# A change to a kernel

A Trainium2 kernel in raw Bass. Each change is traced through the code before it is run; then its result is given, and at the end why.

## The inputs

From the reference program:

~~~python
kernel_name = 'mk_flamingo_gated_d1_seqx_r4_b667d5'
~~~

The reference program's inputs, by name, type and shape:

~~~text
x: float32 [4, 512, 256]
ctx_1024: float32 [4, 1601, 256]
itok_BxS_0_511: int32 [4, 512]
g_xattn: float32 [1]
g_ffn: float32 [1]
L0_xattn_Wq: float32 [256, 256]
L0_xattn_Wkv: float32 [512, 256]
L0_xattn_Wo: float32 [256, 256]
L0_ffn_gate_w: float32 [8, 256]
L0_ffn_w1: float32 [8, 256, 1024]
L0_ffn_b1: float32 [8, 1024]
L0_ffn_w2: float32 [8, 1024, 256]
L0_ffn_b2: float32 [8, 256]
~~~

## The kernel

This version passes the check below. Parts that the changes do not touch are left out, as marked.

~~~python
import itertools
from contextlib import ExitStack, nullcontext
import concourse.bass as bass
from concourse import mybir
P = 128
F32 = mybir.dt.float32
F16 = mybir.dt.float16
BF16 = mybir.dt.bfloat16
I32 = mybir.dt.int32
U8 = mybir.dt.uint8
U32 = mybir.dt.uint32
ALU = mybir.AluOpType
ACT = mybir.ActivationFunctionType
AX_X = mybir.AxisListType.X
HEADS, WIN, TOP_K = 16, 4, 2
EPS = 1e-5
MASKED = -3.0e38
X_SCALE, W_SCALE, H_SCALE = 64.0, 64.0, 4.0
W_UNSCALE = 1.0 / (H_SCALE * W_SCALE) / W_SCALE
def flamingo_layer(nc, x, ctx_in, seg, g_xattn, g_ffn, Wq, Wkv, Wo, gate_w, w1, b1, w2, b2, out):
    B, S, D = x.shape
    CTX = ctx_in.shape[1]
    E, _, F = w1.shape
    T = B * S // P
    TPB = S // P
    HD = D // HEADS
    KC = D // P
    FC = F // P
    HALF = P // 2
    N_FULL = (B * S * TOP_K + E * (HALF - 1)) // P
    SURE = (B * S * TOP_K - E * HALF) // P
    PAIRS = E // 2
    NL = N_FULL + PAIRS
    JOBS = []
    for f in range(N_FULL):
        JOBS.append((False, f))
        if f % 5 == 1 and 5 < f < 22:
            JOBS.append((True, f // 5 - 1))
    NT, ALWAYS = len(JOBS), SURE + PAIRS
    EVEN = [SURE // E + (r < SURE % E) for r in range(E)]
    FIRST_AT = [sum(EVEN[0:r]) for r in range(E)]
    assert NT == NL and JOBS.index((True, PAIRS - 1)) == ALWAYS - 7 and JOBS[ALWAYS] == (False, SURE)
    N_TOK = B * S
    CHUNKS = CTX // P
    CTX_ROWS = CTX + WIN - 1
    SLOTS, HOME = 8, 4
    LATE = T - 4
    SEEN = T - 5
    UNITS = 4 * E
    NONE_AT, TWO_AT = [q for q in range(NT) if JOBS[q][0]], (4, 9, 11, 15, 17, 22)
    SPLITS, split = {}, 4
    for q in range(UNITS - 7):
        SPLITS[q] = list(range(split, split + (0 if q in NONE_AT else 2 if q in TWO_AT else 1)))
        split += len(SPLITS[q])
    assert [u for q in SPLITS for u in SPLITS[q]] == list(range(4, UNITS))
    UC = KC * F // 2
    assert TPB == 4 and KC == 2 and FC == 8 and T == 16 and UNITS == 2 * T and D == 256 and N_FULL == 35 and SURE == 28
    XD = D + E
    xd = nc.dram_tensor("tokens_split", (N_TOK, XD), F32).ap()
    kv_near = [nc.dram_tensor(f"near_rows_{b}", (P, 2 * D), F32).ap() for b in range(B)]
    kv_all = nc.dram_tensor("all_rows", (B * CTX_ROWS, 2 * D), F32).ap()
    x_v = x.rearrange("b (t p) d -> p (b t) d", p=P)
    seg_tiles = seg.rearrange("b (t p) -> (b t) p", p=P)
    ctx_rows = ctx_in.rearrange("b s d -> (b s) d")
# ... lines 65 to 71 left out
    with ExitStack() as ctx:
        def sb(name, shape, dt):
            return ctx.enter_context(nc.sbuf_tensor(name, shape, dt))
        def sem(name):
            return ctx.enter_context(nc.semaphore(name))
# ... lines 77 to 79 left out
        WT = sb("WT", [P, 2, KC, D], F32)
# ... lines 81 to 155 left out
        def over(i, *dims, spare=spare):
            names = " ".join("abc"[:len(dims)])
            n = 1
            for d in dims:
                n *= d
            return spare[:, i:i + n].rearrange(f"p ({names}) -> p {names}", **dict(zip("abc", dims)))
# ... lines 162 to 205 left out
        e_new = sb("e_new", [E, N_FULL], F16)
        e_half = sb("e_half", [E, E], F16)
        valid = over(1828, NL)
        l_pad = over(1696, NL)
        l_tile = over(1408, 3 * N_FULL)
        h_pad = over(1520, PAIRS)
        slot_odd = sb("slot_odd", [HALF, PAIRS], I32)
        slot_row = over(1740, NL).bitcast(I32)
        slot_w = over(1784, NL + PAIRS)
        tile_e = over(1872, N_FULL).bitcast(I32)
        tile_p = over(1908, N_FULL).bitcast(I32)
        tiles_i = sb("tiles_i", [P, 1], I32)
        sel0_16 = sel0.bitcast(F16)
        xg = [sel0[:, XD * i:XD * i + XD] for i in range(4)]
        xg16 = [g[:, 0:D].bitcast(F16) for g in xg]
        xT = [sel0_16[:, 2176 + 512 * i:2688 + 512 * i].rearrange("p (a c) -> p a c", a=4) for i in range(3)]
        y_sb = [sel3[:, 256 * i:256 * i + 256] for i in range(4)]
        y_low = [xn[:, i, :] for i in range(2)]
        y_turn = [xn[:, i, :].rearrange("p (j r) -> p j r", j=KC) for i in range(2)]
        h32 = [sel1[:, 1024 * i:1024 * i + 1024] for i in range(2)]
        kv16 = sel2.bitcast(F16)
        h_hi = [kv16[:, 1024 * i:1024 * i + 1024] for i in range(2)]
        h_lo = [kv16[:, 2048 + 1024 * i:3072 + 1024 * i] for i in range(2)]
        h_both = [kv16.rearrange("p (a x) -> p a x", a=2)[:, :, 1024 * i:1024 * i + 1024] for i in range(2)]
        ps = ctx.enter_context(nc.psum_tensor("ps", [P, 8, 512], F32))
# ... lines 231 to 252 left out
        ps_y = [ps[:, 5, :], ps[:, 6, :]]
        names = """unused x_in0 x_in1 x_in2 x_in3 seg_in wkv_in ctx_in0 ctx_in1 wraw_in small_in w_in0 w_in1 consts cast_consts
            seg_f seg_top_ok seg_top_ps segt_ps segt_ok seg_max_ok seg_flag win_ok
            wkvT_ps wkvT_ok0 wkvT_ok1 ctxT_ps ctxT_ok kv_ps kv_ok kv_out0 kv_out1 kv_out2 kv_out3
            wT_ps wT_ok small_ps small_T gates_t b2_in
            g_ctx g_ctxT_ps g_ctxT g_kv_ps g_kv g_stored
            stats1 aggr1 var1 rstd1_ok shift1_ok xn_ok xnT_ps xnT_ok q_ps sel_in0 sel_in1 sel_in2 sel_in3 sel_in4 sel_in5 sel_in6 sel_in7
            kprod scored masked topped shifted exped summed inverted prob_ok v_ok v_ok_dve aT_ps aT_ok o_ps
            x1_ok squared stats2 aggr2 var2_ok rstd2_ok shift2_ok x2_ok x2_last x2hi_ok xsplit_ok xd_out0 xd_out1 xd_out2 x2T_ps x2T_ok logit_ps logit_ok
            w_hi_ok w_lo_ok out_in
            rt shifts_ok rt_exp comb_ok rt_ps row_ps row_ok pad_hot_ok pad_ps pad_ok span_ps span_ok from_ps from_ok prev_ok tables list_ps tile_ps tile_ok prev_ps comb_in
            half_tables rows_ps
            slot_w_ok gathered0 gathered1 gathered2 gathered3 xT_ps xT_ok xT_in0 xT_in1 xT_in2 h_ps silu_ok hhi_ok hlo_ok y_half y_ps y_low_ok y_sum_ok y_ok scattered out_done""".split()
        s = {n: sem(n) for n in names}
        block = ctx.enter_context(nc.Block(no_gpsimd_drain=True))
        def wait(eng, name, value):
            if not isinstance(value, int) or value > 0:
                eng.wait_ge(s[name], value)
        def slot(u):
            c = u % SLOTS
            if c < HOME:
                return sel[:, c, :, :]
            spot = 16 + 2 * (c - HOME)
            return w_parts[:, spot:spot + 2, :, :].rearrange("p u a c -> p (u a c)").bitcast(F32)\
                .rearrange("p (j c) -> p j c", j=WIN)
        def tiles_in(t, *lags):
            return [0 <= t + lag < T for lag in lags]
        def expert_steps(step, lead, lag):
            for q in range(-lead, NT + lag):
                step(q, q % 4, lambda d: 0 <= q + d < NT)
        def turned_at(u):
            return ps_x2T[:, 0:256] if u < LATE else ps[:, 2 * (u % 2), 0:256]
        def logits_at(u):
            return ps_logit[:, 0:E] if u < LATE or u % 2 else ps[:, 1, 0:E]
        def x2T_at(u):
            return x2T[:, :, :] if u < LATE else late_x2T[:, u % 2, :, :]
        def split_at(u):
            return xsplit[:, u % 3, :] if u < T - 3 else late_split[:, u - T + 3, :]
        def norm_call(u):
            return u // 2 if u < LATE else u - LATE // 2
        def inverse(some):
            return r_rs[:, some].rearrange("p (t o) -> p t o", o=1).to_broadcast([P, some.stop - some.start, E])
        def is_pair(q):
            return JOBS[q][0]
        def list_column(q):
            pair, n = JOBS[q]
            return N_FULL + n if pair else n
        def weight_column(q, i):
            return list_column(q) + i * PAIRS
        def scatters_ahead(q):
            return q + sum(pair for pair, _ in JOBS[0:max(q, 0)])
        def rows_of_half(i):
            return slice(HALF * i, HALF * i + HALF)
        def tile_count(eng):
            return eng.value_load(tiles_i[0:1, 0:1], min_val=SURE, max_val=N_FULL)
        def filled(eng, tiles, q):
            return eng.If(tiles > JOBS[q][1]) if q >= ALWAYS else nullcontext()
        def expert_at(eng, q):
            n = JOBS[q][1]
            return eng.value_load(tile_e[0:1, n:n + 1], min_val=0, max_val=E - 1)
        def pair_registers(eng, name):
            return [eng.alloc_register(f"{name}_{i}") for i in range(2)]
        def experts_in_pair(eng, registers, q):
            rank = 2 * JOBS[q][1]
            eng.reg_load(registers, order_i[0:1, rank + 1:rank + 3])
            return [eng.snap(r, min_val=1, max_val=E) - 1 for r in registers]
        def turned(eng, q):
            if q < 2:
                eng.wait_ge(s["xT_ok"], q + 1)
            else:
                eng.wait_ge(s[f"xT_in{q % 3}"], (q + 1) // 3 * 16)
        def at(v):
            return slice(v, v + 1) if isinstance(v, int) else bass.ds(v, 1)
        def spread_mid(ap, n):
            return ap.rearrange("p (o c) -> p o c", o=1).to_broadcast([P, n, ap.shape[1]])
        def place(v):
            return w_parts[:, at(v), :, :].rearrange("p u a c -> p (u a c)").bitcast(F32)
        def part(v, a):
            return w_parts[:, at(v), a, :].rearrange("p u c -> p (u c)")
        def unit_places(eng, places, u):
            rank, j = u // 4, u % 4
            if j == 0:
                registers = pair_registers(eng, f"unit_{rank}") if rank == 0 else places[2]
                eng.reg_load(registers, order_i[0:1, rank:rank + 2])
                places[:] = [eng.snap(registers[0], min_val=1, max_val=E) if rank else 0,
                             eng.snap(registers[1], min_val=1, max_val=E), registers]
            before_, own, _ = places
            return own * 4 + (j - 2), before_ * 4 + j if j < 2 else own * 4 + (j - 4)
        def flag(eng):
            eng.wait_ge(s["seg_flag"], 1)
            return eng.value_load(general_i[0:1, 0:1], min_val=0, max_val=1)
        def weights_in(eng, t):
            e, k = t // 2, t % 2
            rows = (w1_rows, w2_rows)[k]
            n = (D, F)[k]
            dst = w_parts[:, 2 * t + 2:2 * t + 4, :, :].rearrange("p u a c -> p (u a c)").bitcast(F32)\
                .rearrange("p (k n) -> p k n", k=n // P)
            eng.dma_start(dst, rows[e * n:e * n + n, :].rearrange("(k p) n -> p k n", p=P)).then_inc(s[f"w_in{k}"], 16)
        @block.sync
        def _(sp):
# ... lines 353 to 357 left out
            def tokens_in(b):
                sp.dma_start(xs[:, TPB * b:TPB * b + TPB, :], x_v[:, TPB * b:TPB * b + TPB, :]).then_inc(s[f"x_in{b}"], 16)
            sp.wait_ge(s["wkv_in"], 16)
            tokens_in(2)
            def chunk(n, done, src, dst):
                sp.dma_start(ctx_g, ctx_rows[bass.ds(src, P), :]).then_inc(s["g_ctx"], 16)
                sp.wait_ge(s["g_kv"], n + 1)
                sp.dma_start(kv_all[bass.ds(dst, P), :], kv_g).then_inc(s["g_stored"], 16)
                wait(sp, "g_stored", done * 16 + 16)
                sp.sem_inc(s["unused"], 1)
# ... lines 368 to 378 left out
                    sp.sem_inc(s["unused"], 1)
# ... lines 380 to 412 left out
            sp.dma_start(b2_rows, b2.rearrange("(o e) n -> o (e n)", o=1).to_broadcast([P, E * D])).then_inc(s["b2_in"], 16)
            sp.wait_ge(s["rt"], RT_LIST)
            tiles = tile_count(sp)
            def tokens_turned(q):
                with filled(sp, tiles, q):
                    sp.wait_ge(s[f"gathered{q % 4}"], 16 * (q // 4 + 1))
                    wait(sp, "h_ps", q * 2 - 4)
                    sp.dma_start(xT[q % 3], xg16[q % 4], transpose=True).then_inc(s[f"xT_in{q % 3}"], 16)
            for q in range(2, NT):
                tokens_turned(q)
            for n in range(3):
                sp.wait_ge(s[f"xd_out{n}"], 16 * ((T - n + 2) // 3))
            sp.wait_ge(s["comb_in"], 32)
            sp.wait_ge(s["out_in"], 16 * T)
            wait(sp, "scattered", tiles * 16 + E * 16)
            sp.sem_inc(s["unused"], 1)
        @block.gpsimd
        def _(pool):
            pool.memset(ident[:, :], 0.0).then_inc(s["consts"], 1)
            pool.memset(not_ahead[:, :], 0.0).then_inc(s["consts"], 1)
            pool.memset(ones16[:, :], 1.0).then_inc(s["consts"], 1)
            pool.memset(half[:, :], -0.5).then_inc(s["consts"], 1)
            pool.memset(r_go[:, :, :], 1.0).then_inc(s["consts"], 1)
            pool.memset(far_ahead[:, :], -1.0).then_inc(s["consts"], 1)
            pool.wait_ge(s["consts"], 6)
            pool.affine_select(out=ident[:, :], in_=ident[:, :], compare_op=ALU.not_equal, fill=1.0, base=0,
                               pattern=[[-1, P]], channel_multiplier=1).then_inc(s["consts"], 1)
# ... lines 440 to 449 left out
            def first_norms(n, some):
                pool.wait_ge(s["aggr1"], some.stop)
                pool.tensor_scalar(rstd1[:, some], mv1[:, some, 1], EPS, None, ALU.add).then_inc(s["var1"], 1)
                pool.wait_ge(s["var1"], 2 * n - 1)
                pool.tensor_tensor(rstd1[:, some], rstd1[:, some], half[:, some], ALU.pow).then_inc(s["rstd1_ok"], 1)
                pool.wait_ge(s["rstd1_ok"], n)
                pool.tensor_tensor(shift1[:, some], mv1[:, some, 0], rstd1[:, some], ALU.mult).then_inc(s["var1"], 1)
                pool.wait_ge(s["var1"], 2 * n)
                pool.tensor_scalar(shift1[:, some], shift1[:, some], -1.0, None, ALU.mult).then_inc(s["shift1_ok"], 1)
            first_norms(1, slice(0, TPB))
            pool.wait_ge(s["win_ok"], 1)
# ... lines 461 to 463 left out
            def values(u):
                pool.wait_ge(s["prob_ok"], u + 1)
                v = slot(u)[:, :, D:2 * D].rearrange("p j (h d) -> p j h d", d=HD)
                pr = prob[:, u % 2, :, :].rearrange("p j (h o) -> p j h o", o=1).to_broadcast([P, WIN, HEADS, HD])
                pool.tensor_tensor(v, v, pr, ALU.mult).then_inc(s["v_ok"], 1)
# ... lines 469 to 503 left out
            def remainder(u):
                pool.wait_ge(s["x2hi_ok"], u + 1)
                pool.tensor_tensor(split_at(u)[:, D:2 * D], x2[:, u % 2, :], split_at(u)[:, 0:D], ALU.subtract)\
                    .then_inc(s["xsplit_ok"], 1)
            def shifts(some, found):
                pool.wait_ge(s["rt"], found)
                first = r_m8[:, some, 0:1].to_broadcast([P, some.stop - some.start, E])
                pool.tensor_tensor(r_tmp[:, some, :], logit[:, some, :], first, ALU.subtract).then_inc(s["shifts_ok"], 1)
# ... lines 512 to 539 left out
            pool.wait_ge(s["rt_exp"], 2)
            pool.wait_ge(s["rt"], RT_CUM)
            late = slice(SEEN, T)
            pool.tensor_scalar(r_p[:, late, :], r_ex[:, late, :], gate2[:, 0:1], None, ALU.mult).then_inc(s["comb_ok"], 1)
            pool.wait_ge(s["comb_ok"], 1)
            pool.tensor_tensor(r_p[:, late, :], r_p[:, late, :], r_m16[:, late, :], ALU.mult).then_inc(s["comb_ok"], 1)
            pool.wait_ge(s["rt"], RT_INVERSE)
            pool.wait_ge(s["comb_ok"], 2)
            pool.tensor_tensor(r_comb[:, late, :], r_p[:, late, :], inverse(late), ALU.mult).then_inc(s["comb_ok"], 1)
            for n in range(3):
                pool.wait_ge(s[f"xd_out{n}"], 16 * ((T - n + 2) // 3))
            pool.wait_ge(s["comb_in"], 32)
            pool.wait_ge(s["rt"], RT_SLOT)
            tiles = []
            def tokens_gathered(q):
                if q == JOBS.index((True, 0)):
                    pool.wait_ge(s["rt"], RT_HALF)
                wait(pool, "slot_w_ok", q - 3)
                pool.indirect_dma_start(xg[q % 4], None, xd,
                                        bass.IndirectOffsetOnAxis(slot_row[:, at(list_column(q))], 0))\
                    .then_inc(s[f"gathered{q % 4}"], 16)
            def scattered_to(q, rows, column, n):
                wait(pool, "scattered", n * 16)
                pool.wait_ge(s["y_ok"], q + 1)
                pool.indirect_dma_start(out_rows, bass.IndirectOffsetOnAxis(column, 0), y_sb[q % 4][rows, :], None,
                                        compute_op=ALU.add).then_inc(s["scattered"], 16)
            for q in range(4):
                tokens_gathered(q)
            pool.wait_ge(s["rt"], RT_LIST)
            tiles = tile_count(pool)
            pair_of = pair_registers(pool, "pool_pair")
            def moe(q, k, live):
                if live(1):
                    with filled(pool, tiles, q + 1):
                        column = list_column(q + 1)
                        if is_pair(q + 1):
                            e = experts_in_pair(pool, pair_of, q + 1)
                            turned(pool, q + 1)
                            for i in range(2):
                                product = pool.tensor_tensor(slot_w[:, at(weight_column(q + 1, i))],
                                                             xg[(k + 1) % 4][:, bass.ds(e[i] + D, 1)],
                                                             valid[:, at(column)], ALU.mult)
                            product.then_inc(s["slot_w_ok"], 1)
                        else:
                            e = expert_at(pool, q + 1)
                            turned(pool, q + 1)
                            pool.tensor_tensor(slot_w[:, at(column)], xg[(k + 1) % 4][:, bass.ds(e + D, 1)],
                                               valid[:, at(column)], ALU.mult).then_inc(s["slot_w_ok"], 1)
                if live(5):
                    with filled(pool, tiles, q + 5):
                        tokens_gathered(q + 5)
                if live(-2) and is_pair(q - 2):
                    scattered_to(q - 2, slice(HALF, P), slot_odd[:, at(JOBS[q - 2][1])], scatters_ahead(q - 2) + 1)
                if live(-1):
                    if q == 1:
                        pool.wait_ge(s["out_in"], 16 * T)
                    with filled(pool, tiles, q - 1):
                        rows = slice(0, HALF if is_pair(q - 1) else P)
                        scattered_to(q - 1, rows, slot_row[rows, at(list_column(q - 1))], scatters_ahead(q - 1))
            expert_steps(moe, 1, 1)
            wait(pool, "scattered", tiles * 16 + E * 16)
            pool.sem_inc(s["unused"], 1)
        @block.scalar
        def _(act):
            act.dma_start(ctx0[:, 0, :], ctx_first[:, 0, :]).then_inc(s["ctx_in0"], 16)
            act.dma_start(xs[:, 0:TPB, :], x_v[:, 0:TPB, :]).then_inc(s["x_in0"], 16)
            act.dma_start(xs[:, TPB:2 * TPB, :], x_v[:, TPB:2 * TPB, :]).then_inc(s["x_in1"], 16)
            act.dma_start(gates[:, 0:1], g_xattn.rearrange("(o n) -> o n", o=1).to_broadcast([P, 1]))\
                .then_inc(s["small_in"], 16)
            act.dma_start(gates[:, 1:2], g_ffn.rearrange("(o n) -> o n", o=1).to_broadcast([P, 1]))\
                .then_inc(s["small_in"], 16)
            act.dma_start(b1_raw, b1.rearrange("e (c p) -> (e c) p", p=P)).then_inc(s["small_in"], 16)
            act.dma_start(b2_raw, b2.rearrange("e (c p) -> (e c) p", p=P)).then_inc(s["small_in"], 16)
# ... lines 613 to 619 left out
            def chunk(n):
                act.wait_ge(s["g_ctxT_ps"], n + 1)
                act.activation(ctxT_g.rearrange("p k c -> p (k c)"), ps[:, 6, 0:256], ACT.Copy).then_inc(s["g_ctxT"], 1)
                act.wait_ge(s["g_kv_ps"], n + 1)
                act.activation(kv_g, ps[:, 5, :], ACT.Copy).then_inc(s["g_kv"], 1)
# ... lines 625 to 627 left out
            def keys_values(b):
                act.wait_ge(s["kv_ps"], b + 1)
                act.activation(kv_sb[:, b, :], kv_bank[b], ACT.Copy).then_inc(s["kv_ok"], 1)
            keys_values(0)
            def first_x(u):
                act.wait_ge(s["shift1_ok"], 1 if u < TPB else 2)
                wait(act, "xnT_ps", u - 1)
                wait(act, "squared", u - 5)
                act.activation(xn[:, u % 2, :], xs[:, u, :], ACT.Identity, scale=rstd1[:, u:u + 1],
                               bias=shift1[:, u:u + 1]).then_inc(s["xn_ok"], 1)
            def first_turned(u):
                act.wait_ge(s["xnT_ps"], u + 1)
                wait(act, "q_ps", u)
                act.activation(xnT[:, :, :].rearrange("p k c -> p (k c)"), ps_t[:, 0:256], ACT.Copy)\
                    .then_inc(s["xnT_ok"], 1)
            def exponentials(t):
                act.wait_ge(s["shifted"], t + 1)
                act.activation(weight[t % 2].rearrange("p j h -> p (j h)"),
                               score[t % 2].rearrange("p j h -> p (j h)"), ACT.Exp,
                               scale=float(HD) ** -0.5).then_inc(s["exped"], 1)
            def attended(u):
                act.wait_ge(s["aT_ps"], u + 1)
                wait(act, "o_ps", u)
                act.activation(aT[:, :, :].rearrange("p k c -> p (k c)"), ps_a[:, 0:256], ACT.Copy)\
                    .then_inc(s["aT_ok"], 1)
            def squares(u):
                n = u % 2
                act.wait_ge(s["x1_ok"], u + 1)
                act.wait_ge(s["xnT_ps"], min(u + 5, T))
                act.activation(xn[:, n, :], xs[:, u, :], ACT.Square, scale=-float(D), bias=mv2[:, u % 4, 0:1],
                               accum_out=mv2[:, u % 4, 1:2]).then_inc(s["squared"], 1)
            def second_x(u):
                n, c = u % 2, u % 4
                act.wait_ge(s["shift2_ok"], norm_call(u) + 1)
                wait(act, "x2T_ps", u - 1)
                wait(act, "xsplit_ok", u - 1)
                act.activation(x2[:, n, :], xs[:, u, :], ACT.Identity, scale=rstd2[:, c:c + 1],
                               bias=shift2[:, c:c + 1]).then_inc(s["x2_ok"], 1)
            def first_half(u):
                if u < T - 1:
                    act.wait_ge(s["x2_ok"], u + 1)
                else:
                    act.wait_ge(s["x2_last"], 1)
                if u < T - 3:
                    wait(act, f"xd_out{u % 3}", 16 * (u // 3))
                act.activation(split_at(u)[:, 0:D], x2[:, u % 2, :], ACT.Copy).then_inc(s["x2hi_ok"], 1)
            def token_out(u):
                act.wait_ge(s["xsplit_ok"], u + 1)
                act.dma_start(xd_v[u][:, 0:D], split_at(u).bitcast(F32)).then_inc(s[f"xd_out{u % 3}"], 16)
            def second_turned(u):
                act.wait_ge(s["x2T_ps"], u + 1)
                wait(act, "logit_ps", u if u < LATE else u - 1)
                act.activation(x2T_at(u).rearrange("p k c -> p (k c)"), turned_at(u), ACT.Copy).then_inc(s["x2T_ok"], 1)
            def logits_kept(u):
                act.wait_ge(s["logit_ps"], u + 1)
                act.activation(logit[:, u, :], logits_at(u), ACT.Copy, scale=1.0 / X_SCALE).then_inc(s["logit_ok"], 1)
            def exponentials_of(some, n):
                act.wait_ge(s["shifts_ok"], n)
                act.activation(r_ex[:, some, :], r_tmp[:, some, :], ACT.Exp).then_inc(s["rt_exp"], 1)
# ... lines 687 to 758 left out
            token_out(T - 1)
            act.wait_ge(s["rt"], RT_COMB)
            act.dma_start(xd_comb[:, 0:SEEN, :], r_comb[:, 0:SEEN, :]).then_inc(s["comb_in"], 16)
            exponentials_of(slice(SEEN, T), 2)
            act.activation(var2[:, 0:1], half[:, 0:1], ACT.Silu).then_inc(s["unused"], 1)
            act.wait_ge(s["row_ps"], 1)
            act.activation(pad_row[:, :], ps_row, ACT.Copy).then_inc(s["row_ok"], 1)
# ... lines 766 to 776 left out
            act.wait_ge(s["tile_ps"], 1)
            act.activation(l_tile[:, :], ps_tile[:, 0:3 * N_FULL], ACT.Copy).then_inc(s["tile_ok"], 1)
            places = []
            def split_weights(u):
                raw, to = unit_places(act, places, u)
                wait(act, "w_lo_ok", u - 1)
                act.activation(part(to, 0), place(raw), ACT.Copy, scale=W_SCALE).then_inc(s["w_hi_ok"], 1)
            act.wait_ge(s["rt"], RT_ORDER)
            for k in range(2):
                act.wait_ge(s[f"w_in{k}"], 16 * E)
            for u in range(3):
                split_weights(u)
            def tokens_kept(q):
                act.wait_ge(s["xT_ps"], q + 1)
                act.activation(xT[q].rearrange("p a c -> p (a c)"), ps_x16[:, 512 * q:512 * q + 512], ACT.Copy)\
                    .then_inc(s["xT_ok"], 1)
            tokens_kept(0)
            split_weights(3)
            tokens_kept(1)
            def rows_scaled(t):
                with filled(act, tiles, t):
                    if is_pair(t):
                        act.wait_ge(s["rows_ps"], JOBS[t][1] + 1)
                    else:
                        act.wait_ge(s["y_sum_ok"], t + 1)
                    act.wait_ge(s["slot_w_ok"], t + 1)
                    wait(act, "scattered", scatters_ahead(t - 3) * 16)
                    if is_pair(t):
                        for i in range(2):
                            rows = rows_of_half(i)
                            scaled = act.activation(y_sb[t % 4][rows, :], ps_rows[rows, :], ACT.Copy,
                                                    scale=slot_w[rows, at(weight_column(t, i))])
                        scaled.then_inc(s["y_ok"], 1)
                    else:
                        act.activation(y_sb[t % 4], y_low[t % 2], ACT.Copy, scale=slot_w[:, at(list_column(t))])                            .then_inc(s["y_ok"], 1)
            def moe(q, k, live):
                if live(-2) and q >= ALWAYS:
                    rows_scaled(q - 2)
                if live(0):
                    n = k % 2
                    with filled(act, tiles, q):
# ... lines 818 to 822 left out
                        for c in range(FC):
                            if c % 4 == 0:
                                act.wait_ge(s["h_ps"], q * 2 + (c // 4 + 1))
                                wait(act, "hlo_ok", q * 2 - 4 + (c // 4 + 1))
                            for i, own in enumerate(biases):
                                cols = slice(c * P + i * wide, c * P + i * wide + wide)
                                silu = act.activation(h32[n][:, cols], ps_h[n][:, cols], ACT.Silu, bias=own[:, c:c + 1],
                                                      scale=1.0 / (X_SCALE * W_SCALE))
                            silu.then_inc(s["silu_ok"], 1)
                for u in SPLITS.get(q, []):
                    split_weights(u)
                if live(-2) and q < ALWAYS:
                    rows_scaled(q - 2)
                if q == 0:
# ... lines 837 to 839 left out
                    act.activation(e_prev[:, :], ones16[0:E, :], ACT.Copy, scale=e_from[:, 0:1]).then_inc(s["prev_ok"], 1)
            act.wait_ge(s["rt"], RT_LIST)
            tiles = tile_count(act)
            pair_of = pair_registers(act, "act_pair")
            expert_steps(moe, 2, 2)
        @block.tensor
        def _(pe):
            def spin(n, bank=5):
                for _ in range(n):
                    pe.matmul(ps[:, bank, 0:P], ones16[:, :], ones16[:, :], start=True, stop=True)
# ... lines 850 to 856 left out
            def context_turn(b, bank, first):
                for c in range(KC):
                    mm = pe.transpose(ps[:, bank, first + c * P:first + c * P + P], ctx0[:, b, c * P:c * P + P], ident[:, :])
                return mm
# ... lines 861 to 869 left out
            def keys_values(b):
                pe.wait_ge(s["ctxT_ok"], (b + 1) // 2 + 1)
                for c in range(KC):
                    mm = pe.matmul(kv_bank[b], ctxT[:, b, c, :], WkvT[:, c, :], start=(c == 0), stop=(c == KC - 1))
                mm.then_inc(s["kv_ps"], 1)
# ... lines 875 to 878 left out
            def chunk(n):
                pe.wait_ge(s["g_ctx"], n * 16 + 16)
                for c in range(KC):
                    mm = pe.transpose(ps[:, 6, P * c:P * c + P], ctx_g[:, c * P:c * P + P], ident[:, :])
                mm.then_inc(s["g_ctxT_ps"], 1)
                pe.wait_ge(s["g_ctxT"], n + 1)
                for c in range(KC):
                    mm = pe.matmul(ps[:, 5, :], ctxT_g[:, c, :], WkvT[:, c, :], start=(c == 0), stop=(c == KC - 1))
                mm.then_inc(s["g_kv_ps"], 1)
# ... lines 888 to 898 left out
            def query(u):
                if u == 0:
                    pe.wait_ge(s["wT_ok"], 1)
                pe.wait_ge(s["xnT_ok"], u + 1)
                wait(pe, "kprod", u - 1)
                for c in range(KC):
                    mm = pe.matmul(ps_q[u % 2][:, 0:D], xnT[:, c, :], WqT[:, c, :], start=(c == 0), stop=(c == KC - 1))
                mm.then_inc(s["q_ps"], 1)
            def first_turn(u):
                pe.wait_ge(s["xn_ok"], u + 1)
                wait(pe, "xnT_ok", u)
                for c in range(KC):
                    mm = pe.transpose(ps_t[:, c * P:c * P + P], xn[:, u % 2, c * P:c * P + P], ident[:, :])
                mm.then_inc(s["xnT_ps"], 1)
            def values(u):
                wait(pe, "aT_ok", u)
                for c in range(KC):
                    if u < T - 1:
                        pe.wait_ge(s["v_ok"], u + 1)
                    else:
                        pe.wait_ge(s["v_ok_dve"], c + 1)
                    for j in range(WIN):
                        mm = pe.matmul(ps_a[:, c * P:c * P + P], slot(u)[:, j, D + c * P:D + c * P + P],
                                       ident[:, :], start=(j == 0), stop=(j == WIN - 1))
                mm.then_inc(s["aT_ps"], 1)
            def outputs(u):
                pe.wait_ge(s["aT_ok"], u + 1)
                wait(pe, "x1_ok", u)
                for c in range(KC):
                    mm = pe.matmul(ps_o[:, 0:D], aT[:, c, :], WoT[:, c, :], start=(c == 0), stop=(c == KC - 1))
                mm.then_inc(s["o_ps"], 1)
# ... lines 930 to 945 left out
            def logits(u):
                pe.wait_ge(s["x2T_ok"], u + 1)
                if u == LATE:
                    pe.wait_ge(s["kprod"], T - 1)
                elif u > LATE:
                    pe.wait_ge(s["logit_ok"], u - 1)
                for c in range(KC):
                    mm = pe.matmul(logits_at(u), x2T_at(u)[:, c, :], gateT[:, c, :], start=(c == 0), stop=(c == KC - 1))
                mm.then_inc(s["logit_ps"], 1)
# ... lines 955 to 1007 left out
            spin(36)
            pe.wait_ge(s["rt"], RT_CUM)
            last = r_cum[:, :, T - 1:T].rearrange("p e o -> p (e o)")
            pe.matmul(ps_members, ones16[:, :], last, start=True, stop=True).then_inc(s["rt_ps"], 1)
            pe.matmul(ps_row, ones16[:, :], last, start=True, stop=False)
            pe.matmul(ps_row, far_ahead[:, :], r_m16[:, 0, :], start=False, stop=False)
            pe.matmul(ps_row, ident16[:, :], row16[:, :], start=False, stop=True).then_inc(s["row_ps"], 1)
            pe.matmul(ps_base, not_ahead[:, :], r_m16[:, :, :], start=True, stop=False)
            pe.matmul(ps_base, ones16[:, :], r_cum[:, :, :].rearrange("p e t -> p t e"), start=False, stop=True)\
                .then_inc(s["rt_ps"], 1)
            spin(48)
            pe.wait_ge(s["rt"], RT_FIRST)
            pe.matmul(ps_span[0:E, 0:1], r_first[0:1, :], ident[0:1, 0:1], start=True, stop=True)
            pe.matmul(ps_span[0:E, 1:2], r_first[0:1, :], ident[0:1, 0:1], start=True, stop=False)
            pe.matmul(ps_span[0:E, 1:2], r_tf[0:1, :], ident[0:1, 0:1], start=False, stop=True)
            pe.matmul(ps_span[0:E, 2:3], r_rank[0:1, :], ident[0:1, 0:1], start=True, stop=True).then_inc(s["span_ps"], 1)
            def rows_into_list(first, last):
                for n in range(first, last):
                    mm = pe.matmul(ps_list[:, 1:NL + 1], row_hot[:, n // 2, :, n % 2], col_tok[:, n // 2, :, n % 2],
                                   start=(n == 0), stop=(n == 2 * T - 1))
                return mm
# ... lines 1029 to 1057 left out
            WORD = 4 * 2 * UC * 2
            MOVING, STATIONARY = 16512, 16512 + 2 * P - 2
            place_names = itertools.count()
            def block_byte(register, low, top):
                return pe.snap(pe.snap(register, min_val=low, max_val=top) * WORD)
            def weights_byte(unit, part, column):
                return ((unit * 2 + part) * UC + column) * 2
            def places(first, low, top, constants):
                registers = []
                for constant, start in constants:
                    register = pe.alloc_register(f"place_{next(place_names)}")
                    pe.reg_add(register, first, constant + start)
                    registers.append(register)
                return [pe.snap(register, donate=True, min_val=constant + start + low * WORD,
                                max_val=constant + start + top * WORD, guaranteed_mod_val=(constant + start) % 256,
                                out_of_modulus=256) - start
                        for register, (constant, start) in zip(registers, constants)]
            def weights_at(spot, n):
                return w_bytes[:, bass.ds(spot, n * 2)].bitcast(F16)
            def up_places(firsts, c):
                return [places(first, 0, E, [(weights_byte(kc, part, c * P), STATIONARY)
                                             for kc in range(KC) for part in range(2)]) for first in firsts]
            def down_places(q, firsts, c):
                if is_pair(q):
                    return [places(first, 1, E, [(weights_byte(KC - 4 + c // 4, part, c % 4 * D + j * P), STATIONARY)
                                                 for j in range(KC) for part in range(2)]) for first in firsts]
                return places(firsts[0], 0, E - 1, [(weights_byte(KC + c // 4, 0, c % 4 * D), MOVING)])
            def up_first(q):
                if is_pair(q):
                    return [block_byte(pair_of[i], 0, E) for i in range(2)]
                return [block_byte(before_of[register(JOBS[q][1])], 0, E)]
            def down_first(q):
                if is_pair(q):
                    return [block_byte(pair_of[i], 1, E) for i in range(1, 3)]
                return [block_byte(expert_of[register(JOBS[q][1])], 0, E - 1)]
            def up_chunk(q, c, spots):
                n, wide = q % 2, HALF if is_pair(q) else P
                for side, own in enumerate(spots):
                    to, products = slice(c * P + side * wide, c * P + side * wide + wide), []
                    for kc in range(KC):
                        hi, lo = (weights_at(own[2 * kc + part], P) for part in range(2))
                        products += [(hi, kc), (hi, KC + kc), (lo, kc)]
                    for i, (w, a) in enumerate(products):
                        mm = pe.matmul(ps_h[n][:, to], w, xT[q % 3][:, a, side * wide:side * wide + wide], start=(i == 0),
                                       stop=(i == len(products) - 1))
                if c % 4 == 3:
                    mm.then_inc(s["h_ps"], 1)
# ... lines 1105 to 1133 left out
            def down_chunk(q, c, spots):
                (pair_down_chunk if is_pair(q) else full_down_chunk)(q, c, spots)
            def pair_rows(q):
                m = JOBS[q][1]
                pe.wait_ge(s["y_sum_ok"], q + 1)
                if m > 0:
                    pe.wait_ge(s["y_ok"], JOBS.index((True, m - 1)) + 1)
                for j in range(KC):
                    mm = pe.transpose(ps_rows[:, j * P:j * P + P], xn[:, q % 2, j * P:j * P + P], ident[:, :])
                mm.then_inc(s["rows_ps"], 1)
            def first_tokens(q):
                pe.wait_ge(s[f"gathered{q}"], 16)
                for h in range(4):
                    mm = pe.transpose(ps_x16[:, 512 * q + h * P:512 * q + h * P + P], xg16[q][:, h * P:h * P + P],
                                      ident16[:, :])
                mm.then_inc(s["xT_ps"], 1)
            def register(f):
                return f % 8 if f < spare_at else 8 + f - spare_at
            def registers_for(f):
                n, some = register(f), slice(f, min(f + 4, N_FULL))
                count = some.stop - some.start
                pe.reg_load(before_of[n:n + count], tile_p[0:1, some])
                pe.reg_load(expert_of[n:n + count], tile_e[0:1, some])
            def weights_ready(q, units):
                pair, n = JOBS[q]
                rank = 2 * n + 1 if pair else max(r for r in range(E) if FIRST_AT[r] <= n)
                if rank > 0:
                    pe.wait_ge(s["w_lo_ok"], 4 * rank + units)
# ... lines 1162 to 1231 left out
        def _(dve):
# ... lines 1233 to 1275 left out
            def first_norm(b):
                dve.wait_ge(s[f"x_in{b}"], 16)
                for t in range(TPB * b, TPB * b + TPB):
                    v.bn_stats(st1[:, t, :], xs[:, t, :]).then_inc(s["stats1"], 1)
                for t in range(TPB * b, TPB * b + TPB):
                    dve.wait_ge(s["stats1"], t + 1)
                    v.bn_aggr(mv1[:, t, :], st1[:, t, :]).then_inc(s["aggr1"], 1)
# ... lines 1283 to 1336 left out
            def second_moments(u):
                dve.wait_ge(s["stats2"], u + 1 - LATE)
                wait(dve, "shift2_ok", norm_call(u - 4) + 1)
                v.bn_aggr(mv2[:, u % 4, :], st2[:, :]).then_inc(s["aggr2"], 1)
# ... lines 1341 to 1352 left out
            def link(ins):
                done[0] += 1
                ins.then_inc(s["rt"], 1)
                dve.wait_ge(s["rt"], done[0])
            def by_expert(ap):
                return ap.rearrange("p (t o) -> p t o", o=1).to_broadcast([P, ap.shape[1], E])
            experts = iota[:, 0:E]
            def top_two(some):
                dve.wait_ge(s["logit_ok"], some.stop)
                for t in range(some.start, some.stop):
                    ins = v.max(r_m8[:, t, :], logit[:, t, :])
                link(ins)
                for t in range(some.start, some.stop):
                    ins = v.max_index(r_i8[:, t, :], r_m8[:, t, :], logit[:, t, :])
                link(ins)
            def chosen(some):
                n = some.stop - some.start
                found = r_i8[:, some, 0:2].rearrange("p t (a o) -> p a t o", o=1).to_broadcast([P, 2, n, E])
                numbers = experts.rearrange("p (a t e) -> p a t e", a=1, t=1).to_broadcast([P, 2, n, E])
                link(v.tensor_tensor(r_oh[:, :, some, :], found, numbers, ALU.is_equal))
                link(v.tensor_tensor(r_m16[:, some, :], r_oh[:, 0, some, :], r_oh[:, 1, some, :], ALU.add))
            def last_x():
                dve.wait_ge(s["rstd2_ok"], norm_call(T - 1) + 1)
                dve.wait_ge(s["x2T_ps"], T - 2)
                dve.wait_ge(s["x2hi_ok"], T - 2)
                dve.wait_ge(s["xsplit_ok"], T - 2)
                c = (T - 1) % 4
                v.tensor_scalar(x2[:, 1, :], xs[:, T - 1, :], mv2[:, c:c + 1, 0], rstd2[:, c:c + 1], ALU.subtract, ALU.mult)\
                    .then_inc(s["x2_last"], 1)
# ... lines 1382 to 1445 left out
            def count(ins):
                done[0] += 1
                ins.then_inc(s["rt"], 1)
            def spread_pairs(ap, n):
                return ap.rearrange("p (n o i) -> p n o i", o=1, i=2).to_broadcast([P, ap.shape[1] // 2, n, 2])
            def over_pairs(n, width):
                return twice[:, 0:width, :].rearrange("p (o r) i -> p o r i", o=1).to_broadcast([P, n, width, 2])
# ... lines 1453 to 1456 left out
            for h in range(2):
                dve.wait_ge(s["rt"], RT_HOT + 1 + h)
                count(v.tensor_tensor(col_tok[:, halves_of[h], :, :], col_tok[:, halves_of[h], :, :],
                                      spread_pairs(tok16[:, :], NL), ALU.mult))
            for first in range(0, 2 * T, 8):
# ... lines 1462 to 1465 left out
                if first == 8:
                    dve.wait_ge(s["span_ok"], 1)
                    v.tensor_scalar(e_ended[:, :], iota[0:E, 0:N_FULL], e_col[:, 1:2], None, ALU.is_ge).then_inc(s["tables"], 1)
                    v.tensor_scalar(e_new[:, :], iota[0:E, 0:N_FULL], e_col[:, 0:1], None, ALU.is_equal).then_inc(s["tables"], 1)
                    dve.wait_ge(s["tables"], 1)
                    v.scalar_tensor_tensor(out=e_own[:, :], in0=iota[0:E, 0:N_FULL], scalar=e_col[:, 0:1], in1=e_ended[:, :],
# ... lines 1472 to 1493 left out
            def half_tables():
                v.tensor_tensor(e_none[:, :], e_col[:, 0:1], e_col[:, 1:2], ALU.is_equal).then_inc(s["half_tables"], 1)
                dve.wait_ge(s["half_tables"], 1)
                v.tensor_scalar(e_half[:, :], iota[0:E, 0:E], e_col[:, 2:3], e_none[:, 0:1], ALU.is_equal, ALU.mult)\
                    .then_inc(s["half_tables"], 1)
# ... lines 1499 to 1502 left out
                    pads, known = (ps_half[rows, E * n:E * n + E].rearrange("p (m i) -> p i m", i=2)[:, i, :] for n in range(2))
                    link(v.scalar_tensor_tensor(out=h_pad[rows, :], in0=known, scalar=0.5,
                                                in1=tok_f[rows, 0:1].to_broadcast([HALF, PAIRS]),
                                                op0=ALU.is_lt, op1=ALU.mult))
                    link(v.tensor_tensor(h_pad[rows, :], h_pad[rows, :], pads, ALU.add))
                link(v.scalar_tensor_tensor(out=h_pad[:, :], in0=listed, scalar=0.5, in1=h_pad[:, :],
                                            op0=ALU.is_lt, op1=ALU.mult))
                link(v.scalar_tensor_tensor(out=slot_row[:, N_FULL:NL], in0=listed, scalar=-1.0, in1=h_pad[:, :],
                                            op0=ALU.add, op1=ALU.add))
                link(v.tensor_copy(slot_odd[:, :], slot_row[HALF:P, N_FULL:NL]))
                assert done[0] == RT_HALF
            def experts_above():
                link(v.tensor_scalar(r_key[:, :], r_rank[:, :], -1.0, None, ALU.add))
                above = r_key[:, :].rearrange("p (e o) -> p e o", o=1).to_broadcast([P, E, E])
                link(v.tensor_tensor(r_by[:, :, :], spread_mid(r_rank[:, :], E), above, ALU.is_equal))
                link(v.tensor_tensor(r_by[:, :, :], r_by[:, :, :], spread_mid(iota[:, 1:E + 1], E), ALU.mult))
                link(v.tensor_reduce(r_prev[:, :], r_by[:, :, :], AX_X, ALU.add))
                assert done[0] == RT_PREV
            places = []
            def split_weights(u):
                raw, to = unit_places(dve, places, u)
                dve.wait_ge(s["w_hi_ok"], u + 1)
                v.scalar_tensor_tensor(out=part(to, 1), in0=place(raw), scalar=W_SCALE, in1=part(to, 0),
                                       op0=ALU.mult, op1=ALU.subtract).then_inc(s["w_lo_ok"], 1)
            for u in range(4):
# ... lines 1528 to 1531 left out
            def own_biases(q):
                pair_bias[:] = [b2T[:, bass.ds(e * KC, KC)].rearrange("p (j o) -> p j o", o=1).to_broadcast([P, KC, HALF])
                                for e in experts_in_pair(dve, pair_of, q)]
            def halves(q, n, h):
                cols = slice(512 * h, 512 * h + 512)
                dve.wait_ge(s["silu_ok"], q * FC + 4 * (h + 1))
                wait(dve, "y_ps" if h else "y_half", q - 1)
                v.tensor_scalar(h_hi[n][:, cols], h32[n][:, cols], H_SCALE, None, ALU.mult).then_inc(s["hhi_ok"], 1)
                dve.wait_ge(s["hhi_ok"], q * 2 + (h + 1))
                v.scalar_tensor_tensor(out=h_lo[n][:, cols], in0=h32[n][:, cols], scalar=H_SCALE,
                                       in1=h_hi[n][:, cols], op0=ALU.mult, op1=ALU.subtract).then_inc(s["hlo_ok"], 1)
            def moe(q, k, live):
                n, m = k % 2, (k + 1) % 2
# ... lines 1545 to 1569 left out
            def rows_out(q, k, m):
                with filled(dve, tiles, q - 1):
# ... lines 1572 to 1575 left out
                    own = b2_rows[:, bass.ds(dve.snap(expert_of[f % 4], min_val=0, max_val=E - 1) * D, D)]
                    dve.wait_ge(s["y_ps"], q)
                    wait(dve, "y_ok", q - 2)
                    if t == 0:
                        dve.wait_ge(s["b2_in"], 16)
                    v.scalar_tensor_tensor(out=y_low[m], in0=own, scalar=H_SCALE * W_SCALE, in1=ps_y[m][:, D:2 * D],
                                           op0=ALU.mult, op1=ALU.add).then_inc(s["y_low_ok"], 1)
                    wait(dve, "y_low_ok", q)
                    v.tensor_tensor(y_low[m], ps_y[m][:, 0:D], y_low[m], ALU.add).then_inc(s["y_sum_ok"], 1)
            def pair_out(q, k, m):
                sides = ps_y[m].rearrange("p (j a r) -> p a j r", j=KC, a=2)
                dve.wait_ge(s["y_ps"], q)
                wait(dve, "y_ok", q - 2)
                for i in range(2):
                    rows = rows_of_half(i)
                    low = v.scalar_tensor_tensor(out=y_turn[m][:, :, rows], in0=pair_bias[i], scalar=H_SCALE * W_SCALE,
                                                 in1=sides[:, 1, :, rows], op0=ALU.mult, op1=ALU.add)
                low.then_inc(s["y_low_ok"], 1)
                wait(dve, "y_low_ok", q)
                v.tensor_tensor(y_turn[m], sides[:, 0, :, :], y_turn[m], ALU.add).then_inc(s["y_sum_ok"], 1)
            expert_steps(moe, 2, 1)
RT_SEEN, RT_COMB = 2, 8
RT_TOP, RT_CUM, RT_INVERSE, RT_FIRST, RT_HOT, RT_ROWS, RT_ORDER = 10, 13, 15, 22, 30, 35, 41
RT_SLOT, RT_LIST, RT_PREV, RT_PLACES, RT_HALF = 45, 47, 51, 52, 59
TABLES = 3
_INS = ["x", "ctx_1024", "itok_BxS_0_511", "g_xattn", "g_ffn", "L0_xattn_Wq", "L0_xattn_Wkv", "L0_xattn_Wo",
        "L0_ffn_gate_w", "L0_ffn_w1", "L0_ffn_b1", "L0_ffn_w2", "L0_ffn_b2"]
def kernel(**inputs):
# ... lines 1604 to 1609 left out
    for name in _INS:
        a = _np.ascontiguousarray(inputs[name])
        arrays[f"in_{name}"] = a
        args.append(nc.dram_tensor(f"in_{name}", a.shape, _mybir.dt.from_np(a.dtype), kind="ExternalInput").ap())
    shape = inputs["x"].shape
    args.append(nc.dram_tensor("out_0", shape, _mybir.dt.float32, kind="ExternalOutput").ap())
# ... lines 1616 to 1619 left out
~~~

## The check

Each version is built for the chip and then run in the instruction-level simulator with its race detector on. The run must end, and the outputs must be finite and agree with the reference within bounds. A version can fail by a data race, a semaphore race, a deadlock, NaN or inf, wrong values, a read of memory that it has not written, or a refusal by the build. The simulator fills memory that was never written with NaN and refuses most reads of bytes that still belong to an earlier tile.

## Change 1, to the kernel above

~~~diff
--- before.py
+++ after.py
@@ -215,6 +215,7 @@
         tile_e = over(1872, N_FULL).bitcast(I32)
         tile_p = over(1908, N_FULL).bitcast(I32)
         tiles_i = sb("tiles_i", [P, 1], I32)
+        tile_new = sb("tile_new", [P, N_FULL], I32)
         sel0_16 = sel0.bitcast(F16)
         xg = [sel0[:, XD * i:XD * i + XD] for i in range(4)]
         xg16 = [g[:, 0:D].bitcast(F16) for g in xg]
@@ -262,7 +263,7 @@
             w_hi_ok w_lo_ok out_in
             rt shifts_ok rt_exp comb_ok rt_ps row_ps row_ok pad_hot_ok pad_ps pad_ok span_ps span_ok from_ps from_ok prev_ok tables list_ps tile_ps tile_ok prev_ps comb_in
             half_tables rows_ps
-            slot_w_ok gathered0 gathered1 gathered2 gathered3 xT_ps xT_ok xT_in0 xT_in1 xT_in2 h_ps silu_ok hhi_ok hlo_ok y_half y_ps y_low_ok y_sum_ok y_ok scattered out_done""".split()
+            slot_w_ok gathered0 gathered1 gathered2 gathered3 xT_ps xT_ok xT_in0 xT_in1 xT_in2 h_ps silu_ok hhi_ok hlo_ok y_half y_ps y_low_ok y_sum_ok y_ok scattered0 scattered1 out_done""".split()
         s = {n: sem(n) for n in names}
         block = ctx.enter_context(nc.Block(no_gpsimd_drain=True))
         def wait(eng, name, value):
@@ -301,6 +302,9 @@
             return list_column(q) + i * PAIRS
         def scatters_ahead(q):
             return q + sum(pair for pair, _ in JOBS[0:max(q, 0)])
+        def landed(eng, n):
+            if n >= 0:
+                eng.wait_ge(s[f"scattered{n % 2}"], 16 * (n // 2 + 1))
         def rows_of_half(i):
             return slice(HALF * i, HALF * i + HALF)
         def tile_count(eng):
@@ -424,7 +428,6 @@
                 sp.wait_ge(s[f"xd_out{n}"], 16 * ((T - n + 2) // 3))
             sp.wait_ge(s["comb_in"], 32)
             sp.wait_ge(s["out_in"], 16 * T)
-            wait(sp, "scattered", tiles * 16 + E * 16)
             sp.sem_inc(s["unused"], 1)
         @block.gpsimd
         def _(pool):
@@ -559,10 +562,18 @@
                                         bass.IndirectOffsetOnAxis(slot_row[:, at(list_column(q))], 0))\
                     .then_inc(s[f"gathered{q % 4}"], 16)
             def scattered_to(q, rows, column, n):
-                wait(pool, "scattered", n * 16)
+                pair, f = JOBS[q]
+                if pair or f < 4 or is_pair(q - 1):
+                    landed(pool, n - 2)
+                    landed(pool, n - 1)
+                else:
+                    other = pool.value_load(tile_new[0:1, f:f + 1], min_val=0, max_val=16)
+                    landed(pool, n - 2)
+                    pool.wait_ge(s[f"scattered{(n - 1) % 2}"], other + 16 * ((n - 1) // 2))
+                    pool.sem_inc(s["unused"], 1)
                 pool.wait_ge(s["y_ok"], q + 1)
                 pool.indirect_dma_start(out_rows, bass.IndirectOffsetOnAxis(column, 0), y_sb[q % 4][rows, :], None,
-                                        compute_op=ALU.add).then_inc(s["scattered"], 16)
+                                        compute_op=ALU.add).then_inc(s[f"scattered{n % 2}"], 16)
             for q in range(4):
                 tokens_gathered(q)
             pool.wait_ge(s["rt"], RT_LIST)
@@ -593,11 +604,16 @@
                 if live(-1):
                     if q == 1:
                         pool.wait_ge(s["out_in"], 16 * T)
+                        pool.wait_ge(s["rt"], RT_PREV)
                     with filled(pool, tiles, q - 1):
                         rows = slice(0, HALF if is_pair(q - 1) else P)
                         scattered_to(q - 1, rows, slot_row[rows, at(list_column(q - 1))], scatters_ahead(q - 1))
             expert_steps(moe, 1, 1)
-            wait(pool, "scattered", tiles * 16 + E * 16)
+            for n in (scatters_ahead(ALWAYS) - 2, scatters_ahead(ALWAYS) - 1):
+                landed(pool, n)
+            for q in range(ALWAYS, NT):
+                with filled(pool, tiles, q):
+                    landed(pool, scatters_ahead(q))
             pool.sem_inc(s["unused"], 1)
         @block.scalar
         def _(act):
@@ -800,7 +816,7 @@
                     else:
                         act.wait_ge(s["y_sum_ok"], t + 1)
                     act.wait_ge(s["slot_w_ok"], t + 1)
-                    wait(act, "scattered", scatters_ahead(t - 3) * 16)
+                    landed(act, scatters_ahead(t - 3) - 1 if t > 3 else -1)
                     if is_pair(t):
                         for i in range(2):
                             rows = rows_of_half(i)
@@ -1512,6 +1528,7 @@
                 link(v.tensor_copy(slot_odd[:, :], slot_row[HALF:P, N_FULL:NL]))
                 assert done[0] == RT_HALF
             def experts_above():
+                v.tensor_scalar(tile_new[:, :], l_tile[:, 2 * N_FULL:3 * N_FULL], 16.0, None, ALU.mult)
                 link(v.tensor_scalar(r_key[:, :], r_rank[:, :], -1.0, None, ALU.add))
                 above = r_key[:, :].rearrange("p (e o) -> p e o", o=1).to_broadcast([P, E, E])
                 link(v.tensor_tensor(r_by[:, :, :], spread_mid(r_rank[:, :], E), above, ALU.is_equal))
~~~

### Trace

1. Hunks in order.
- `tile_new = sb("tile_new", [P, N_FULL], I32)`: 35 int32, 140 bytes per partition.
- Names: `scattered` becomes `scattered0`, `scattered1`.
- `landed(eng, n)`: waits `scattered{n % 2}` >= 16*(n//2+1).
- sync: the last wait on scatters is removed.
- `scattered_to`: scatter n increments `scattered{n % 2}`. It waits for n-2, and for n-1 either always or by a value read from `tile_new`.
- gpsimd: `RT_PREV` wait at q == 1; new final waits.
- scalar `rows_scaled`: waits for one numbered scatter instead of a total.
- vector `experts_above`: writes `tile_new` from `l_tile[:, 70:105]` times 16.

2. Sizes. T = 16 and P = 128 give 2048 tokens and 4096 choices. E = 8 satisfies N_FULL = (4096+504)//128 = 35 and SURE = 3584//128 = 28. PAIRS = 4, NT = 39, ALWAYS = 32. Pairs follow f = 6, 11, 16, 21, so they are jobs 7, 13, 19, 25, which agrees with ALWAYS - 7 = 25. One semaphore more stays modest against the 256 on the core, of which some are reserved. The `sb` total cannot be formed from the printed lines.

3. Numbering of scatters. `scatters_ahead(q)` is q plus the pairs before q. Jobs 0 to 6 use n = 0..6. Job 7, a pair, uses n = 7 and then 8. Job 8 uses n = 9. In `moe`, the `live(-2)` branch for the second half stands before `live(-1)`: at q = 9 the pool issues job 7's n = 8, then job 8's n = 9. Issue order is therefore n order, with no gap. Job 31 has n = 35, and job 32, if filled, has n = 36.

4. Can two scatters in flight share a semaphore? Scatter n waits `landed(pool, n - 2)` on both branches, and n-2 is the last earlier user of that parity. For n = 6 the wait is `scattered0` >= 16*(4//2+1) = 48, reached only by n = 0, 2, 4. The Trainium skill's DMA page warns that a later DMA's partial increments can fill a count when two share a semaphore. Here each semaphore has one DMA in flight, so a full multiple of 16 names its DMA. The semaphore race is closed.

5. The conditional wait. Take job 5, n = 5, f = 5: `landed(pool, 3)` is `scattered1` >= 32, then `scattered0` >= other + 32. With other = 16 that is 48, exactly n = 4 landed. With other = 0 it is 32, already met because scatter 4 waited for n = 2. At job 34 (f = 30), n = 38: `scattered1` >= other + 288. Scatter 37 is the nineteenth odd one and ends at 304, so other = 16 is the full wait. A register plus a constant as wait value has the form of the old `tiles * 16 + E * 16`.

6. Could `other` be 32? `e_new` is `iota == e_col[:, 0]`, one at each expert's first tile. Two experts share a first tile only if one has no full tile, that is about 64 or fewer choices, against a mean of 512. A sum of 2 would break `max_val=16` and wait for too much; with drawn routing this is remote. That section three of `l_tile` is the sum of `e_new` over experts is decided in left-out lines (matmul into `ps_tile`). The three sections and the three tables (`TABLES = 3`) are consistent with it. This stays a residual risk.

7. Who writes `tile_new` before it is read? The vector engine writes it at the head of `experts_above`, whose four links bring `rt` from 47 to `RT_PREV` = 51. The write has no increment, but later instructions on the same in-order engine do, and each link waits. The pool waits for `RT_PREV` at q == 1, before job 0's scatter; the first `value_load` is for f = 4. The visibility page speaks against reading an unsignalled result in the very next vector instruction; the next one reads `r_rank`, not `tile_new`. Closed by `pool.wait_ge(s["rt"], RT_PREV)`.

8. The source `l_tile`: scalar writes it with `tile_ok`. The vector engine reaches `RT_LIST` = 47 after `tile_e` is made, presumably from `l_tile`; those lines are left out. The range is spare[1408:1513], and `h_pad` starts at 1520, so it does not overlap. The operand is SBUF fp32 to SBUF int32 with an immediate, legal on VectorE; 0 and 16 convert exactly.

9. Does the new `RT_PREV` wait make a cycle? At q = 2 the pool already calls `tokens_gathered(7)`, which waits for `RT_HALF` = 59. The vector engine reaches 51 in the first step of its `moe`, without needing a scatter. No cycle appears.

10. Do overlapping scatters touch the same rows? The DMA page warns that an accumulate loses another's write to the same bytes. With other = 0, scatters n-1 and n are consecutive full tiles f-1 and f of one expert. A token is in an expert's list once, so member rows are disjoint. Scatter n-2 has landed. Across experts the flag forces the wait.
Pads: a last full tile may have up to 63 empty slots, whose zero adds still read and write a row. For a token outside the expert, `ps_row` is the expert's count, less a running sum of `r_m16[:, 0, :]` through `far_ahead`, plus `row16`. That is count plus rank among non-members in the first 128 tokens, so pads appear to be tokens outside the expert. If so, these would not meet member rows of tile f-1. The pad tables are partly left out. Should the race detector judge an indirect destination as the whole tensor, two unordered adds would be reported; nothing printed shows that.

11. Neighbours of pairs. For job 7, `pair` waits both n-2 and n-1; the same holds for its second half. Job 8 has `is_pair(q - 1)`, so it also waits for n = 7 and 8. A half list of another expert is never in flight beside a full tile.

12. Reuse of `y_sb`. Job t overwrites slot t%4, used by t-4. For t = 4: `scatters_ahead(1) - 1` = 0, job 0's scatter. For t = 11: `scatters_ahead(8) - 1` = 8, job 7's second half. Scatter 8 was issued only after n = 7 landed, so both halves have been read. For t = 12: `scatters_ahead(9) - 1` = 9, job 8. For t = 38: 35+4-1 = 38, job 34. For t = 3 there is no wait and the slot is new. The weaker total does not expose a slot.

13. Ending. The pool waits n = 34 and 35 (288 each), then under `filled` each of n = 36..42. With tiles = 28 there are 36 scatters, 18 per semaphore, 288 each. With tiles = 35 the last is n = 42, `scattered0` >= 352, that is 22 even scatters. The sync engine's wait was a duplicate, as the pool waits before it ends.

14. Weighing. Counts, slot reuse, ordering of `tile_new` and completion all close. The riskiest access is the overlap of two accumulating scatters of one expert; the line that closes it is `other + 16 * ((n - 1) // 2)` with disjoint lists. What remains is the unseen content of the third `l_tile` section, pad rows, and a coarse reading of indirect destinations. The forecast is that it passes.

Verdict before the run: it passes the check (chance of passing: 66 in 100).

### Result

The version failed with a data race.

~~~text
RaceCondition: Single-core race (core 0)
READ(out_0) without proper synchronization with prior op WRITE(out_0) that updates scattered0 to 256, but this READ only waited on scattered0 >= 240. Both are SDMA packets (numbered per (queue, engine) ring, over the whole run, in the order their producers registered them): prior is packet #79 on SWDGE queue 0 (qPoolDynamic) engine 14; current is packet #81 on SWDGE queue 0 (qPoolDynamic) engine 14: same ring (engine 14), but no packet from #79 up to (not including) #81 carries DMB, and a bit on the later packet itself orders nothing before it. Remedy: DMB on the earlier packet (or one between [cut]
Prior Instruction I-1800 :  PL DMACopy out=[dt.float32@out_0_set:[[256, 2048], [1, 256]]] in=[dt.float32@sel_set+6656:[[8192, 128], [1, 256]], dt.int32@sel_set+7906:[[8192, 128], [1, 1]], R[Pool_last_index_1798]] queue=qPoolDynamic mode=Copy oob_is_err=True cce_op=AluOpType.add single_packet=False ant_dge_precooked=False  update:S[scattered0]+=16
Current Instruction I-1843 :  PL DMACopy out=[dt.float32@out_0_set:[[256, 2048], [1, 256]]] in=[dt.float32@sel_set+6912:[[8192, 128], [1, 256]], dt.int32@sel_set+7907:[[8192, 128], [1, 1]], R[Pool_last_index_1841]] queue=qPoolDynamic mode=Copy oob_is_err=True cce_op=AluOpType.add single_packet=False ant_dge_precooked=False  update:S[scattered1]+=16
~~~

## Why change 1 failed

Another version passed the same check. Against the failing version (the hunks that bear on the fault; 9 others are left out):

~~~diff
--- before.py
+++ after.py
@@ -562,18 +559,10 @@
                                         bass.IndirectOffsetOnAxis(slot_row[:, at(list_column(q))], 0))\
                     .then_inc(s[f"gathered{q % 4}"], 16)
             def scattered_to(q, rows, column, n):
-                pair, f = JOBS[q]
-                if pair or f < 4 or is_pair(q - 1):
-                    landed(pool, n - 2)
-                    landed(pool, n - 1)
-                else:
-                    other = pool.value_load(tile_new[0:1, f:f + 1], min_val=0, max_val=16)
-                    landed(pool, n - 2)
-                    pool.wait_ge(s[f"scattered{(n - 1) % 2}"], other + 16 * ((n - 1) // 2))
-                    pool.sem_inc(s["unused"], 1)
+                wait(pool, "scattered", n * 16)
                 pool.wait_ge(s["y_ok"], q + 1)
                 pool.indirect_dma_start(out_rows, bass.IndirectOffsetOnAxis(column, 0), y_sb[q % 4][rows, :], None,
-                                        compute_op=ALU.add).then_inc(s[f"scattered{n % 2}"], 16)
+                                        compute_op=ALU.add).then_inc(s["scattered"], 16)
             for q in range(4):
                 tokens_gathered(q)
             pool.wait_ge(s["rt"], RT_LIST)
~~~

The message names the pair. The prior accumulate raised `scattered0` to 256 = 16 × 16, which is scatter n = 30. The current one updates `scattered1` and waited only for 240, so it is n = 31: job 27, f = 23, with `y_sb[3]` after `y_sb[2]`, matching the 256-element step. `other + 16 * ((n - 1) // 2)` is 0 + 240, so `tile_new` held 0. That wait is already met by n = 28. `landed(pool, n - 2)` covers n = 29, and `y_ok` brings only job 23's scatter with it. Nothing orders scatter 31's read of `out_0` after scatter 30's write.

The deciding rule is in the message: no wait covers the earlier write, and sharing the ring does not order the two packets when no packet from the earlier one up to the later one carries DMB. The DMA page agrees that two DMAs are unordered and that an accumulate beside another access of the same bytes can lose one.

In the repair, `wait(pool, "scattered", n * 16)` restores the full chain that protected the first kernel. That cures the race; the nine other hunks are not printed.

On a chip, harm needs a row common to both tiles. The printed operand is all 2048 rows. Whether the checker compared whole tensors or met a shared pad row is not shown, so harm is unclear.

The trace in hindsight. Step 10 stood at the right place. It named the alternative, that two unordered adds would be reported if the destination counts as a whole, and dropped it with "nothing printed shows that". It assumed that disjoint member lists suffice and that pads "appear to be tokens outside the expert", on partly printed pad tables.

The printed code already showed the exposure. `out_rows` is passed whole with a runtime offset, and step 5 had worked out that `other` = 0 makes the wait already met. Two accumulates on one tensor are then left with no semaphore between them, safe only by the data.

Step 14 was false in naming `other + 16 * ((n - 1) // 2)` as the line that closes this; it is the line that opens it. Step 4 is sound about sharing a semaphore, but that says nothing about order between the two parities. The counts in steps 3, 5, 12 and 13 recount correctly.

To carry over. When a change lets two accumulating indirect DMAs into one tensor overlap because their index lists should be disjoint, take every case where the new wait is already met as an unordered read and write, unless disjoint rows, pads included, are proved and the checker is known to compare rows.
